# A change to a kernel

A Trainium2 kernel in raw Bass. Each change is traced through the code before it is run; then its result is given, and at the end why.

## The inputs

From the reference program:

~~~python
kernel_name = 'mk_adaln_attn_ffn_d1_seqx_r4_13d50c'
~~~

The reference program's inputs, by name, type and shape:

~~~text
x: float32 [2, 1024, 256]
cond_1024: float32 [2, 256]
mask_SxS_bk0: bool [1024, 1024]
L0_cond_score_w: float32 [256, 1]
L0_cond_score_b: float32 [1]
L0_attn_rms_w: float32 [256]
L0_attn_in_proj: float32 [256, 1024]
L0_attn_conv_w: float32 [512, 4]
L0_attn_conv_b: float32 [512]
L0_attn_x_proj: float32 [512, 48]
L0_attn_dt_w: float32 [16, 512]
L0_attn_dt_b: float32 [512]
L0_attn_A_log: float32 [512, 16]
L0_attn_D: float32 [512]
L0_attn_out_proj: float32 [512, 256]
L0_cond2_Wq: float32 [256, 256]
L0_cond2_Wk: float32 [256, 256]
L0_cond2_Wv: float32 [256, 256]
L0_cond2_Wt: float32 [256, 256]
L0_cond2_Wo: float32 [256, 256]
L0_ffn_w1_w: float32 [1024, 256]
L0_ffn_w1_s: float32 [1024]
L0_ffn_w2_w: float32 [1024, 256]
L0_ffn_w2_s: float32 [1024]
L0_ffn_h1_w: float32 [1024, 1024]
L0_ffn_h1_s: float32 [1024]
L0_ffn_h2_w: float32 [1024, 1024]
L0_ffn_h2_s: float32 [1024]
L0_ffn_w3_w: float32 [256, 1024]
L0_ffn_w3_s: float32 [256]
~~~

## The kernel

This version passes the check below. Parts that the changes do not touch are left out, as marked.

~~~python
import numpy as np
import concourse.bass as bass
from concourse import mybir
from concourse.alu_op_type import AluOpType as ALU
from contextlib import ExitStack
F32 = mybir.dt.float32
BF16 = mybir.dt.bfloat16
U8 = mybir.dt.uint8
I32 = mybir.dt.int32
ACT = mybir.ActivationFunctionType
AX = mybir.AxisListType
P = 128
B, S, DM = 2, 1024, 256
DI, NS, DR, KC = 512, 16, 16, 4
NH, HE = 16, 16
HID = 1024
KD = DM // P
CT = DI // P
T = 512
NT = T // P
HALVES = S // T
NCH = B * HALVES
NG = B * S // P
GB = S // P
KH = HID // P
FLT_MAX = float(np.finfo(np.float32).max)
EPS = 1e-5
VEC = {}
_at = 0
for _name, _n in (("rms_w", KD), ("conv_w", CT * KC), ("conv_b", CT), ("dt_b", CT), ("A_log", CT * NS), ("D", CT),
                  ("score_w", KD), ("cond", KD * B), ("score_b", 1), ("w1_s", KH), ("w2_s", KH), ("h1_s", KH),
                  ("h2_s", KH), ("w3_s", KD)):
    VEC[_name] = (_at, _at + _n)
    _at += _n
NVEC = _at
BROWS = 2
BSLOTS = 5
PIECES = NS // BROWS
def prologue_slots(n):
    return {1: [("T", n, 0), ("T", n, 1)], 2: [("I", n, 0), ("I", n, 1)], 3: [("I", n, 2), ("I", n, 3)],
            4: [("V", n, 0), ("V", n, 1)], 5: [("V", n, 2), ("V", n, 3)], 7: [("X", n, 0), ("Z", n, 0)],
            8: [("XT", n, 0), ("Z", n, 1)], 9: [("Z", n, 2), ("Z", n, 3)], 10: [("D", n, 0), ("D", n, 1)],
            11: [("D", n, 2), ("D", n, 3)]}
def epilogue_slots(e):
    last = 14 if e == 2 else 12
    return {0: [("Y", e, 1), ("Y", e, 3)], 6: [("O", e, 0), ("O", e, 1)],
            last: [("R", e, 0), ("R", e, 1)]}
def attention_jobs(b):
    return [(name, b, 0) for name in ("A", "G", "M", "RR", "S0", "S1", "PT", "YV", "VV", "WO")]
def all_slots():
    head = [("F", 0, 0), ("TP", 0, 0), ("U", 0, 0)]
    head += [("T", 0, k) for k in range(KD)] + [("I", 0, m) for m in range(CT)] + [("V", 0, m) for m in range(CT)]
    head += [("X", 0, 0), ("XT", 0, 0)] + [("D", 0, m) for m in range(CT)]
    beside = {(c, s): [] for c in range(NCH) for s in range(NS)}
    for c in range(NCH):
        if c == 0:
            beside[0, 0] += [("Z", 0, 0), ("Z", 0, 1)]
            beside[0, 1] += [("Z", 0, 2), ("Z", 0, 3)]
        else:
            for s, jobs in epilogue_slots(c - 1).items():
                beside[c, s] += jobs
        if c + 1 < NCH:
            for s, jobs in prologue_slots(c + 1).items():
                beside[c, s] += jobs
    for i, job in enumerate(attention_jobs(0)):
        beside[NCH - 1, 4 + i] += [job]
    tail = []
    for s, jobs in sorted(epilogue_slots(NCH - 1).items()):
        tail += jobs
    tail += attention_jobs(1)
    tail += [("W12", 0, 0), ("FL", 0, 0), ("H1", 0, 0), ("H2", 0, 0), ("W3", 0, 0), ("FB", 0, 0), ("FB", 1, 0)]
    return head, beside, tail
BATCH_STEPS = [f"{x}{i}" for i in range(GB // 2) for x in ("turn_x", "turn_x_out")]
BATCH_STEPS += ["a", "a_out", "g", "g_out", "m", "m_out", "r", "r_out", "s0", "s0_out", "s1", "s1_out"]
BATCH_STEPS += [f"{x}{i}" for i in range(GB // 2) for x in ("v", "v_out")]
TILE_STEPS = ["mask"] + [f"{x}{h}" for h in range(NH) for x in ("row", "add", "max", "neg", "exp", "recip", "norm", "turn", "turn_out", "pv")]
TILE_STEPS += ["o_out", "turn_o", "turn_o_out", "wo", "wo_out", "w12", "w1_out", "w2_out", "silu", "gated", "h1", "h1_out", "gelu1",
               "h2", "h2_out", "gelu2", "w3", "w3_out", "turn_f", "sum"]
HEAD, BESIDE, TAIL = all_slots()
ORDER = HEAD + [job for c in range(NCH) for s in range(NS) for job in BESIDE[c, s]] + TAIL
INDEX = {job: q for q, job in enumerate(ORDER)}
def build(nc, x, w_in, w_out, w_x, w_dt, wq, wqT, wk, wvT, wtT, woT, f1, f2, fh1, fh2, f3, mask, vecs, consts, out):
    ctx = ExitStack()
    with ctx:
        def sb(name, shape, dt=F32):
            return ctx.enter_context(nc.sbuf_tensor(name, shape, dt))
        def sem(name):
            return ctx.enter_context(nc.semaphore(name))
# ... lines 89 to 139 left out
        def v(name):
            lo, hi = VEC[name]
            return vec[:, lo:hi]
        def xi(n):
            return par[n % 2][:, 0, :].rearrange("p (m t) -> p m t", m=CT)
        def delta(n):
            return par[n % 2][:, 1, :].rearrange("p (m t) -> p m t", m=CT)
        def dx(n):
            return par[n % 2][:, 2, :].rearrange("p (m t) -> p m t", m=CT)
        def gate(n):
            return par[n % 2][:, 3, :].rearrange("p (m t) -> p m t", m=CT)
        def xs(n):
            return par[n % 2][:, 1, 0:NT * DM].rearrange("p (i d) -> p i d", i=NT)
        def xnT(n):
            return par[n % 2 if n else 1][:, 1, NT * DM:NT * DM + KD * T].rearrange("p (k t) -> p k t", k=KD)
# ... lines 155 to 182 left out
        dA = ctx.enter_context(nc.psum_tensor("dA", [P, 2, T], F32))
        hT = ctx.enter_context(nc.psum_tensor("hT", [P, 2, DI], F32))
        yacc = ctx.enter_context(nc.psum_tensor("yacc", [P, 2, DI], F32))
        pp = ctx.enter_context(nc.psum_tensor("pp", [P, 2, 512], F32))
        brow = nc.dram_tensor("brow", [NCH, NS, T], F32, kind="Internal").ap()
# ... lines 188 to 198 left out
        sp_ready, delta_ready, dx_ready = sem("sp_ready"), sem("delta_ready"), sem("dx_ready")
# ... lines 200 to 210 left out
        def wait_full(eng, job):
            eng.wait_ge(job_full, INDEX[job] + 1)
        def wait_read(eng, job):
            q = INDEX[job]
            eng.wait_ge(job_free[q % 2], q // 2 + 1)
        def bank(job):
            return pp[:, INDEX[job] % 2, :]
        def freed(job):
            return job_free[INDEX[job] % 2]
        def batch_base(b):
            return b * (len(BATCH_STEPS) + GB * len(TILE_STEPS))
        def step(eng, b, name, i=None):
            if i is None:
                at = batch_base(b) + BATCH_STEPS.index(name)
                if at:
                    eng.wait_ge(chain, at)
            else:
                eng.wait_ge(chain, i * len(TILE_STEPS) + (batch_base(b) + len(BATCH_STEPS) + TILE_STEPS.index(name)))
        class Own:
            def __init__(self, eng, s):
                self.eng, self.s, self.n = eng, s, 0
            def mark(self, ins):
                ins.then_inc(self.s, 1)
                self.n += 1
                return self.n
            def after(self, n=None):
                self.eng.wait_ge(self.s, self.n if n is None else n)
        @block.sync
        def _(sp):
            def load_x(c):
                g = c * NT
                sp.dma_start(xt[:, g:g + NT, :], x[g * P:(g + NT) * P, :].rearrange("(g p) d -> p g d", p=P)).then_inc(s_x[c], 16)
            load_x(0)
            load_x(1)
            sp.dma_start(vec[:, :], vecs).then_inc(s_vec, 16)
            sp.dma_start(con[:, :], consts).then_inc(s_vec, 16)
            sp.dma_start(win, w_in.rearrange("(k p) o -> p k o", p=P)).then_inc(s_w, 16)
            sp.dma_start(wx[:, :, :], w_x.rearrange("(m p) o -> p m o", p=P)).then_inc(s_w, 16)
            sp.dma_start(wdt[:, :], w_dt).then_inc(s_w, 16)
            load_x(2)
            load_x(3)
            for i, w in enumerate((wq, wqT, wk, wvT, woT)):
                sp.dma_start(aw[:, i, :, :], w.rearrange("(k p) o -> p k o", p=P)).then_inc(s_aw, 16)
            sp.dma_start(wt, wtT.rearrange("(k p) o -> p k o", p=P)).then_inc(s_aw, 16)
            sp.dma_start(wo[:, :, :], w_out.rearrange("(m p) o -> p m o", p=P)).then_inc(s_aw, 16)
            sp.dma_start(mrow, mask[0:1, :].to_broadcast([NH, S])).then_inc(s_mrow, 16)
            for n in range(NCH):
                wait_read(sp, ("X", n, 0))
                sp.dma_start(brow[n], dbc[DR:DR + NS, :]).then_inc(brow_out, 16)
                sp.wait_ge(brow_out, 16 * (n + 1))
                for j in range(PIECES):
                    piece = PIECES * n + j
                    if piece >= BSLOTS:
                        sp.wait_ge(bx_ready, 2 * BROWS * (piece - BSLOTS + 1))
                    slot = piece % BSLOTS
                    src = brow[n:n + 1, j * BROWS:(j + 1) * BROWS, :].to_broadcast([P, BROWS, T])
                    sp.dma_start(Bb[:, slot * BROWS:(slot + 1) * BROWS, :], src).then_inc(bb_in[slot], 16)
            wait_full(sp, ("Z", NCH - 1, 3))
            sp.dma_start(W1, f1.rearrange("(k p) o -> p k o", p=P)).then_inc(s_ff1, 16)
            sp.dma_start(W2, f2.rearrange("(k p) o -> p k o", p=P)).then_inc(s_ff2, 16)
            sp.dma_start(W3, f3.rearrange("(k p) o -> p k o", p=P)).then_inc(s_ff3, 16)
            wait_full(sp, ("O", NCH - 2, 1))
            sp.dma_start(H1, fh1.rearrange("(k p) o -> p k o", p=P)).then_inc(s_ffh1, 16)
            sp.wait_ge(hT_ready, NCH * NS * NT)
            sp.dma_start(H2, fh2.rearrange("(k p) o -> p k o", p=P)).then_inc(s_ffh2, 16)
            sp.dma_start(mask_w, mask.bitcast(I32).rearrange("(g p) w -> p g w", p=P)).then_inc(mask_in, 16)
            sp.wait_ge(red_done, 2 * NCH * NS)
            sp.dma_start(mask_0, mask[0:1, :].bitcast(I32).to_broadcast([P, S // 4])).then_inc(mask_in, 16)
            for i in range(2 * B):
                sp.wait_ge(out_ready, i + 1)
                g = i * NT
                sp.dma_start(out[g * P:(g + NT) * P, :].rearrange("(g p) d -> p g d", p=P), outs[:, i // 2, i % 2 * NT:i % 2 * NT + NT, :]).then_inc(out_done, 16)
            sp.wait_ge(out_done, 16 * 2 * B)
            sp.wait_ge(flag_ready, 1)
            with sp.If(sp.value_load(flag_i[0:1, 0:1], min_val=0, max_val=1)):
                for b in range(B):
                    base = batch_base(b) + len(BATCH_STEPS)
                    for i in range(GB):
                        step(sp, b, "mask", i)
                        sp.dma_start(gmask, mask[i * P:(i + 1) * P, :]).then_inc(gmask_in, 16)
                        sp.wait_ge(chain, (i + 1) * len(TILE_STEPS) + base)
                        g = b * GB + i
                        sp.dma_start(out[g * P:(g + 1) * P, :], gout).then_inc(gout_done, 16)
                        sp.wait_ge(gout_done, 16 * (g + 1))
        @block.tensor
        def _(pe):
            mm = nc.tensor.matmul
            def job_F(job, o):
                pe.wait_ge(s_vec, 32)
                for b in range(B):
                    for k in range(KD):
                        c0 = VEC["cond"][0] + k * B + b
                        last = mm(o[:, b:b + 1], vec[:, c0:c0 + 1].to_broadcast([P, P]), v("score_w")[:, k:k + 1], start=k == 0, stop=k == KD - 1)
                return last
            def job_TP(job, o):
                pe.wait_ge(s_aw, 16 * 7)
                cond = v("cond").rearrange("p (k b) -> p k b", k=KD)
                for m in range(KD):
                    for k in range(KD):
                        last = mm(o[:, m * B:(m + 1) * B], wt[:, k, m * P:(m + 1) * P], cond[:, k, :], start=k == 0, stop=k == KD - 1)
                return last
            def job_U(job, o):
                wait_read(pe, ("TP", 0, 0))
                for k in range(KD):
                    for m in range(KD):
                        last = mm(o[:, k * B * NH:(k + 1) * B * NH], aw[:, 0, m, k * P:(k + 1) * P], tpD[:, m, :, :], start=m == 0, stop=m == KD - 1)
                return last
            def job_T(job, o):
                _, n, k = job
                pe.wait_ge(xs_ready, n + 1)
                for i in range(NT):
                    last = nc.tensor.transpose(o[:, i * P:(i + 1) * P], xs(n)[:, i, k * P:(k + 1) * P], ident)
                return last
            def in_proj(n, o, col):
                wait_read(pe, ("T", n, 1))
                for k in range(KD):
                    last = mm(o, win[:, k, col:col + P], xnT(n)[:, k, :], start=k == 0, stop=k == KD - 1)
                return last
            def job_I(job, o):
                _, n, m = job
                if n == 0 and m == 0:
                    wait_read(pe, ("T", n, 0))
                    pe.wait_ge(s_w, 48)
                return in_proj(n, o, m * P)
            def job_Z(job, o):
                _, n, m = job
                return in_proj(n, o, DI + m * P)
            def job_V(job, o):
                _, n, m = job
                wait_read(pe, ("I", n, m))
                pe.wait_ge(halo_ready, n + 1)
                if n == 0 and m == 0:
                    pe.wait_ge(diag_ready, CT * KC + CT)
                for k in range(KC):
                    last = mm(o, dg[:, m, k, :], xr3[:, m, k:k + T], start=k == 0, stop=k == KC - 1)
                return last
            def job_X(job, o):
                _, n, _ = job
                pe.wait_ge(xi_ready, n + 1)
                for m in range(CT):
                    last = mm(o[0:DR + 2 * NS, :], wx[:, m, :], xi(n)[:, m, :], start=m == 0, stop=m == CT - 1)
                return last
            def job_XT(job, o):
                _, n, _ = job
                wait_read(pe, ("X", n, 0))
                w = DR + 2 * NS
                for i in range(NT):
                    last = nc.tensor.transpose(o[:, i * w:(i + 1) * w], dbc[:, i * P:(i + 1) * P], ident[0:w, 0:w])
                return last
            def job_D(job, o):
                _, n, m = job
                wait_read(pe, ("X", n, 0))
                return mm(o, wdt[:, m * P:(m + 1) * P], dbc[0:DR, :], start=True, stop=True)
            def skip(o, e, i, m, first):
                mm(o[:, m * P:(m + 1) * P], diagD[:, m, :], xi(e)[:, m, i * P:(i + 1) * P], start=first, stop=False, skip_group_check=True)
            def add_turned(o, m, src, last):
                return mm(o[:, m * P:(m + 1) * P], src, ident, start=False, stop=last, is_transpose=True, skip_group_check=True)
            def job_Y(job, o):
                _, e, i = job
                pe.wait_ge(mac_done, 2 * (NS * (e + 1) - 1) + i // 2 + 1)
                for m in range(CT):
                    skip(o, e, i, m, m == 0)
                for m in range(CT):
                    last = add_turned(o, m, yTd[:, e % 2, i // 2, m * P:(m + 1) * P], True)
                return last
            def job_O(job, o):
                _, e, j = job
                for i in (1, 3):
                    wait_read(pe, ("Y", e, i))
                pe.wait_ge(gated, 2 * (e + 1))
                for i in range(2):
                    t0 = (2 * j + i) * P
                    for m in range(CT):
                        last = mm(o[:, i * DM:(i + 1) * DM], dx(e)[:, m, t0:t0 + P], wo[:, m, :], start=m == 0, stop=m == CT - 1)
                return last
            def job_R(job, o):
                _, e, j = job
                wait_read(pe, ("O", e, j))
                for k in range(KD):
                    for i in range(2):
                        g = e * NT + 2 * j + i
                        last = nc.tensor.transpose(o[:, (2 * k + i) * P:(2 * k + i + 1) * P], xt[:, g, k * P:(k + 1) * P], ident)
                return last
# ... lines 394 to 404 left out
            def rows_by_heads(b, o, w):
                for k in range(KD):
                    for i in range(GB):
                        last = mm(o[:, k * NH:(k + 1) * NH], xt[:, b * GB + i, k * P:(k + 1) * P], w[:, i, :], start=i == 0, stop=i == GB - 1)
                return last
            def weight_by_heads(o, w, src):
                for m in range(KD):
                    for k in range(KD):
                        last = mm(o[:, m * NH:(m + 1) * NH], aw[:, w, k, m * P:(m + 1) * P], src[:, k, :], start=k == 0, stop=k == KD - 1)
                return last
            def job_G(job, o):
                wait_read(pe, ("A", job[1], 0))
                return rows_by_heads(job[1], o, a_sb)
            def job_M(job, o):
                wait_read(pe, ("G", job[1], 0))
                return weight_by_heads(o, 1, g_sb)
            def job_RR(job, o):
                wait_read(pe, ("M", job[1], 0))
                return weight_by_heads(o, 2, qD)
            def scores(job, o, j):
                wait_read(pe, ("RR", job[1], 0))
                for k in range(KD):
                    last = mm(o[0:NH, :], r_sb[:, k, :], x1T[:, k, j * 512:(j + 1) * 512], start=k == 0, stop=k == KD - 1)
                return last
            def job_S0(job, o):
                return scores(job, o, 0)
            def job_S1(job, o):
                return scores(job, o, 1)
            def job_PT(job, o):
                pe.wait_ge(pn_ready, job[1] + 1)
                for i in range(GB):
                    last = nc.tensor.transpose(o[:, i * NH:(i + 1) * NH], sm[:, i * P:(i + 1) * P], ident[0:NH, 0:NH])
                return last
            def job_YV(job, o):
                wait_read(pe, ("PT", job[1], 0))
                return rows_by_heads(job[1], o, pT)
            def job_VV(job, o):
                wait_read(pe, ("YV", job[1], 0))
                return weight_by_heads(o, 3, yv)
            def job_WO(job, o):
                wait_read(pe, ("VV", job[1], 0))
                for m in range(KD):
                    for k in range(KD):
                        last = mm(o[:, m:m + 1], aw[:, 4, k, m * P:(m + 1) * P], ov[:, k:k + 1], start=k == 0, stop=k == KD - 1)
                return last
            def ffn(o, w, src, outs, ins):
                for m in range(outs):
                    for k in range(ins):
                        last = mm(o[:, m * B:(m + 1) * B], w[:, k, m * P:(m + 1) * P], src[:, k, :], start=k == 0, stop=k == ins - 1)
                return last
            def job_W12(job, o):
                wait_read(pe, ("WO", 0, 0))
                wait_read(pe, ("WO", 1, 0))
                pe.wait_ge(s_ff1, 16)
                ffn(o[:, 0:KH * B], W1, z_sb, KH, KD)
                pe.wait_ge(s_ff2, 16)
                return ffn(o[:, KH * B:2 * KH * B], W2, z_sb, KH, KD)
            def job_FL(job, o):
                pe.wait_ge(flag_row, 1)
                return nc.tensor.transpose(o[0:1, 0:P], flag[:, 0:1], ident)
            def job_H1(job, o):
                pe.wait_ge(f_h, 1)
                pe.wait_ge(s_ffh1, 16)
                return ffn(o, H1, ff[:, 0, :, :], KH, KH)
            def job_H2(job, o):
                pe.wait_ge(f_h, 2)
                pe.wait_ge(s_ffh2, 16)
                return ffn(o, H2, ff[:, 1, :, :], KH, KH)
            def job_W3(job, o):
                pe.wait_ge(f_h, 3)
                pe.wait_ge(s_ff3, 16)
                return ffn(o, W3, ff[:, 0, :, :], KD, KH)
            def job_FB(job, o):
                wait_read(pe, ("W3", 0, 0))
                for k in range(KD):
                    last = nc.tensor.transpose(o[:, k * P:(k + 1) * P], fo[:, k, job[1]:job[1] + 1].to_broadcast([P, P]), ident)
                return last
            jobs = dict(F=job_F, TP=job_TP, U=job_U, T=job_T, I=job_I, Z=job_Z, V=job_V, X=job_X, XT=job_XT, D=job_D, Y=job_Y,
                        O=job_O, R=job_R, A=job_A, G=job_G, M=job_M, RR=job_RR, S0=job_S0, S1=job_S1, PT=job_PT, YV=job_YV,
                        VV=job_VV, WO=job_WO, W12=job_W12, FL=job_FL, H1=job_H1, H2=job_H2, W3=job_W3, FB=job_FB)
            def run(job):
                q = INDEX[job]
                if q >= 2:
                    pe.wait_ge(job_free[q % 2], q // 2)
                jobs[job[0]](job, bank(job)).then_inc(job_full, 1)
            def transposes(n, i):
                if i == 0:
                    pe.wait_ge(scan_done, CT * (n + 1))
                e = 2 * n + i // 2
                if e >= 1:
                    pe.wait_ge(mac_done if i % 2 else mul_done, e)
                for m in range(CT):
                    last = nc.tensor.transpose(hT[:, i % 2, m * P:(m + 1) * P], hb[:, n % 3, m, i * P:(i + 1) * P], ident)
                last.then_inc(hT_ready, 1)
# ... lines 499 to 513 left out
            for b in range(B):
                pe.wait_ge(ss_act, 4 if b == 0 else 12)
                if b == 0:
                    pe.wait_ge(ss_dve, 4)
# ... lines 518 to 550 left out
                def did(ins):
                    ins.then_inc(chain, 1)
# ... lines 553 to 599 left out
                    def layer(dst, w, src, outs_, ins_):
                        for m in range(outs_):
                            for k in range(ins_):
                                last = mm(dst(m), w[:, k, m * P:(m + 1) * P], src[:, k, :], start=k == 0, stop=k == ins_ - 1)
                        return last
                    def in_hT(m):
                        return hT[:, m // 4, (m % 4) * P:(m % 4 + 1) * P]
                    def in_yacc(m):
                        return yacc[:, m // 4, (m % 4) * P:(m % 4 + 1) * P]
                    def in_pp(m):
                        return pp[:, 0, m * P:(m + 1) * P]
# ... lines 611 to 631 left out
        def _(act):
            A = nc.scalar.activation
            own = Own(act, act_own)
            def ev_U(job, o):
                return A(u[:, :, :], o[:, 0:KD * B * NH].rearrange("p (k j) -> p k j", k=KD), ACT.Copy)
            def ev_T(job, o):
                _, n, k = job
                if n == 1:
                    wait_full(act, ("Z", 0, 3))
                return A(xnT(n)[:, k, :], o, ACT.Copy, scale=v("rms_w")[:, k:k + 1])
            def ev_I(job, o):
                _, n, m = job
                if m == 0:
                    if n % HALVES == 0:
                        if n == 0:
                            act.wait_ge(init_done, 1)
                        else:
                            wait_full(act, ("V", n - 1, 3))
                        A(xr3[:, :, 0:KC - 1], zero[:, :, :], ACT.Copy).then_inc(halo_ready, 1)
                    else:
                        wait_full(act, ("V", n - 1, 3))
                        wait_read(act, ("I", n - 1, 3))
# ... lines 654 to 657 left out
            def ev_V(job, o):
                _, n, m = job
                if n >= 2:
                    wait_full(act, ("Y", n - 2, 3))
                    act.wait_ge(red_done, 2 * NS * (n - 1))
                return A(xi(n)[:, m, :], o, ACT.Identity, bias=v("conv_b")[:, m:m + 1])
            def silu(n, both):
                for m in range(CT):
                    wait_read(act, ("V", n, m))
                A(xi(n), xi(n), ACT.Silu).then_inc(xi_ready, 1)
                if both:
                    silu_gate(n - 1)
            def silu_gate(n):
                for m in range(CT):
                    wait_read(act, ("Z", n, m))
                A(gate(n), gate(n), ACT.Silu).then_inc(gate_ready, 1)
            def ev_X(job, o):
                _, n, _ = job
                if n:
                    wait_full(act, ("D", n - 1, 3))
                    act.wait_ge(brow_out, 16 * n)
                return A(dbc[:, :], o[0:DR + 2 * NS, :], ACT.Copy)
            def ev_XT(job, o):
                _, n, _ = job
                if n >= 2:
                    act.wait_ge(mac_done, 2 * NS * (n - 1))
                w = DR + 2 * NS
                return A(CTs[:, n % 2, :, :], o[:, 0:NT * w].rearrange("p (i w) -> p i w", i=NT)[:, :, DR + NS:w], ACT.Copy)
            def ev_Z(job, o):
                _, n, m = job
                if n >= 2:
                    wait_read(act, ("Y", n - 2, 3))
                    wait_read(act, ("Y", n - 2, 1))
                    act.wait_ge(gated, 2 * (n - 1))
                return A(gate(n)[:, m, :], o, ACT.Copy)
            def ev_D(job, o):
                _, n, m = job
                if m == 0:
                    if n:
                        wait_full(act, ("Z", n, 3))
                    if n >= 2:
                        wait_full(act, ("O", n - 2, 1))
                A(delta(n)[:, m, :], o, ACT.Abs, bias=v("dt_b")[:, m:m + 1])
                return A(dx(n)[:, m, :], o, ACT.Relu, bias=v("dt_b")[:, m:m + 1])
            def softplus(n):
                for m in range(CT):
                    wait_read(act, ("D", n, m))
                own.mark(A(delta(n), delta(n), ACT.Exp, scale=-1.0))
                own.after()
                A(delta(n), delta(n), ACT.Ln, bias=1.0).then_inc(sp_ready, 1)
            def ev_R(job, o):
                _, e, j = job
                if e == HALVES:
                    wait_full(act, ("S1", 0, 0))
                if e == 0 and j == 0:
                    act.wait_ge(ss_dve, 4 + GB + 1)
                t0 = (e % HALVES) * T + 2 * j * P
                return A(x1T[:, :, t0:t0 + 2 * P], o.rearrange("p (k t) -> p k t", k=KD), ACT.Copy)
            def ev_A(job, o):
                return A(a_sb[:, :, :], o[:, 0:GB * NH].rearrange("p (i h) -> p i h", i=GB), ACT.Copy)
            def ev_G(job, o):
                return A(g_sb[:, :, :], o[:, 0:KD * NH].rearrange("p (k h) -> p k h", k=KD), ACT.Copy)
            def ev_RR(job, o):
                return A(r_sb[:, :, :], o[:, 0:KD * NH].rearrange("p (k h) -> p k h", k=KD), ACT.Copy, scale=HE ** -0.5)
            def softmax(b):
                act.wait_ge(mx_ready, b + 1)
                A(sm[:, :], sm[:, :], ACT.Exp, bias=st[:, 1:2], accum_out=st[:, 2:3]).then_inc(p_ready, 1)
            def ev_PT(job, o):
                return A(pT[:, :, :], o[:, 0:GB * NH].rearrange("p (i h) -> p i h", i=GB), ACT.Copy)
            def ev_YV(job, o):
                return A(yv[:, :, :], o[:, 0:KD * NH].rearrange("p (k h) -> p k h", k=KD), ACT.Copy)
            def ev_WO(job, o):
                return A(z_sb[:, :, job[1]], o[:, 0:KD], ACT.Copy)
            evs = dict(U=ev_U, T=ev_T, I=ev_I, V=ev_V, X=ev_X, XT=ev_XT, Z=ev_Z, D=ev_D, R=ev_R, A=ev_A, G=ev_G, RR=ev_RR,
                       PT=ev_PT, YV=ev_YV, WO=ev_WO)
            def after_job(job):
                name, n, i = job
                if name == "V" and i == CT - 1:
                    silu(n, n > 0)
                if name == "D" and i == CT - 1:
                    softplus(n)
                if name == "S1":
                    softmax(n)
            def read(job):
                if job[0] in evs:
                    wait_full(act, job)
                    evs[job[0]](job, bank(job)).then_inc(freed(job), 1)
                after_job(job)
            def square(g):
                if g % NT == 0 or (g < GB and g % NT == 1):
                    act.wait_ge(s_x[g // NT], 16)
                A(hb[:, 0, g % CT, 0:DM], xt[:, g, :], ACT.Square, accum_out=ss[:, g:g + 1]).then_inc(ss_act, 1)
            for i, g in enumerate(range(1, GB, 2)):
                if i:
                    act.wait_ge(ss_act, i)
                square(g)
            wait_read(act, ("F", 0, 0))
            A(fr[:, 1, :], fr[:, 0, :], ACT.Exp, scale=-1.0).then_inc(fe_ready, 1)
            def rstd(b):
                act.wait_ge(ss_act, 4 if b == 0 else 12)
                if b == 0:
                    act.wait_ge(ss_dve, 4)
                    act.wait_ge(init_done, 1)
                gs = slice(b * GB, (b + 1) * GB)
                own.mark(A(lnv[:, gs], ss[:, gs], ACT.Ln, bias=eps[:, :], scale=1.0 / DM))
                own.after()
                A(lnv[:, gs], lnv[:, gs], ACT.Exp, scale=-0.5).then_inc(rstd_ready, 1)
            rstd(0)
            act.wait_ge(s_vec, 32)
            A(Aneg[:, :], v("A_log"), ACT.Exp).then_inc(aexp_ready, 1)
            for g in range(GB, 2 * GB):
                act.wait_ge(ss_act, 4 + g - GB)
                square(g)
            rstd(1)
            act.wait_ge(mag_pe, 2)
            for i in range(2):
                A(magrow[:, i * 512:(i + 1) * 512], hT[:, i, :], ACT.Copy).then_inc(mag_act, 1)
            for job in HEAD:
                read(job)
            def exp_step(n, m):
                c, s = n // NS, n % NS
                i = n * CT + m
                if s == 0 and m == 0:
                    act.wait_ge(delta_ready, c + 1)
                if n == 0 and m == 0:
                    act.wait_ge(A_ready, 1)
                if i >= 2:
                    act.wait_ge(scan_done, i - 1)
                A(dA[:, m % 2, :], delta(c)[:, m, :], ACT.Exp, scale=Aneg[:, m * NS + s:m * NS + s + 1]).then_inc(da_ready, 1)
            def mul_step(n, i):
                c, s = n // NS, n % NS
                e = 2 * n + i // 2
                act.wait_ge(hT_ready, NT * n + i + 1)
                if e >= 2:
                    act.wait_ge(red_done, e - 1)
                A(hc[:, e % 2, :], hT[:, 0, :], ACT.Copy, scale=CTs[:, c % 2, i, s:s + 1]).then_inc(mul_done, 1)
            def carry_step(n):
                c, s = n // NS, n % NS
                if c % HALVES == 0:
                    act.wait_ge(scan_done, CT * (n + 1))
                    A(carry[:, s, :], hb[:, n % 3, :, T - 1], ACT.Copy).then_inc(carry_done, 1)
            for c in range(NCH):
                for s in range(NS):
                    n = c * NS + s
                    exp_step(n, 0)
                    exp_step(n, 1)
                    if n:
                        mul_step(n - 1, 0)
                    exp_step(n, 2)
                    exp_step(n, 3)
                    if n:
                        mul_step(n - 1, 2)
                        carry_step(n - 1)
                    for job in BESIDE[c, s]:
                        read(job)
                    if c == NCH - 1 and s == 8:
                        silu_gate(NCH - 1)
            n = NCH * NS
            mul_step(n - 1, 0)
            mul_step(n - 1, 2)
            for job in TAIL:
                read(job)
                if job[0] == "W12":
                    act.wait_ge(f_scaled, 1)
                    A(ff[:, 2, :, :], ff[:, 2, :, :], ACT.Silu).then_inc(f_silu, 1)
                if job[0] in ("H1", "H2"):
                    i = 1 if job[0] == "H1" else 2
                    wait_read(act, job)
                    A(ff[:, i % 2, :, :], ff[:, 2, :, :], ACT.Gelu).then_inc(f_h, 1)
            def general_batch(b):
                def did(ins):
                    ins.then_inc(chain, 1)
# ... lines 830 to 861 left out
            with act.If(act.value_load(flag_i[0:1, 0:1], min_val=0, max_val=1)):
                for b in range(B):
                    general_batch(b)
        @block.gpsimd
        def _(pool):
            nc.gpsimd.memset(eps[:, :], EPS)
            nc.gpsimd.memset(zero[:, :, :], 0.0).then_inc(init_done, 1)
            pool.wait_ge(s_vec, 32)
            for m in range(CT):
                for k in range(KC):
                    nc.gpsimd.tensor_scalar(dg[:, m, k, :], ident, v("conv_w")[:, m * KC + k:m * KC + k + 1], 1.0, ALU.mult, ALU.mult).then_inc(diag_ready, 1)
            for m in range(CT):
                nc.gpsimd.tensor_scalar(diagD[:, m, :], ident, v("D")[:, m:m + 1], 1.0, ALU.mult, ALU.mult).then_inc(diag_ready, 1)
            def input_step(n, pair):
                c, s = n // NS, n % NS
                piece = n // BROWS
                row = (piece % BSLOTS) * BROWS + s % BROWS
                if s % BROWS == 0 and pair == 0:
                    pool.wait_ge(bb_in[piece % BSLOTS], 16 * (piece // BSLOTS + 1))
                if s == 0 and pair == 0:
                    pool.wait_ge(dx_ready, c + 1)
                if n >= 3:
                    pool.wait_ge(hT_ready, NT * (n - 2))
                    if (n - 3) // NS % HALVES == 0:
                        done = (n - 3) // NS // HALVES * NS + (n - 3) % NS + 1
                        pool.wait_ge(carry_done, done)
                ms = slice(2 * pair, 2 * pair + 2)
                nc.gpsimd.tensor_tensor(hb[:, n % 3, ms, :], dx(c)[:, ms, :], Bb[:, row:row + 1, :].to_broadcast([P, 2, T]), ALU.mult).then_inc(bx_ready, 1)
            def dx_step(c):
                pool.wait_ge(delta_ready, c + 1)
                pool.wait_ge(xi_ready, c + 1)
                nc.gpsimd.tensor_tensor(dx(c), delta(c), xi(c), ALU.mult).then_inc(dx_ready, 1)
            dx_step(0)
            for c in range(NCH):
                for s in range(NS):
                    n = c * NS + s
                    input_step(n, 0)
                    input_step(n, 1)
                    if s == 13 and c + 1 < NCH:
                        dx_step(c + 1)
        @block.vector
        def _(dve):
            V = nc.vector
            own = Own(dve, dve_own)
            def rows(c):
                if c >= 2:
                    dve.wait_ge(scan_done, NS * CT * (c - 1))
                for i in range(NT):
                    g = c * NT + i
                    last = V.tensor_scalar(xs(c)[:, i, :], xt[:, g, :], scl[:, g:g + 1], None, ALU.mult)
                last.then_inc(xs_ready, 1)
            def ev_F(job, o):
                return V.tensor_scalar(fr[:, 0, :], o[:, 0:B], v("score_b"), None, ALU.add)
            def ev_TP(job, o):
                tp = o[:, 0:KD * B].rearrange("p (m b) -> p m b", m=KD)
                return V.tensor_tensor(tpD[:, :, :, :], bm[:, :, None, :].to_broadcast([P, KD, B, NH]), tp[:, :, :, None].to_broadcast([P, KD, B, NH]), ALU.mult)
            def gate_tile(e, i, o):
                dve.wait_ge(gate_ready, e + 1)
                t0 = slice(i * P, (i + 1) * P)
                return V.tensor_tensor(dx(e)[:, :, t0], o.rearrange("p (m t) -> p m t", m=CT), gate(e)[:, :, t0], ALU.mult)
            def gate_even(e):
                for i in (0, 2):
                    dve.wait_ge(red_done, 2 * (NS * (e + 1) - 1) + i // 2 + 1)
                    gate_tile(e, i, yacc[:, i // 2, :]).then_inc(gated, 1)
            def ev_Y(job, o):
                return gate_tile(job[1], job[2], o)
            def ev_O(job, o):
                _, e, j = job
                for i in range(2):
                    g = e * NT + 2 * j + i
                    last = V.scalar_tensor_tensor(xt[:, g, :], xt[:, g, :], keep1[:, g:g + 1], o[:, i * DM:(i + 1) * DM], ALU.mult, ALU.add)
                return last
            def ev_M(job, o):
                return V.tensor_tensor(qD[:, :, :], o[:, 0:KD * NH].rearrange("p (m h) -> p m h", m=KD), bm, ALU.mult)
            def ev_S0(job, o):
                if job[1]:
                    wait_full(dve, ("PT", 0, 0))
                return V.tensor_tensor(sm[:, 0:512], o[0:NH, :], negm[:, 0:512], ALU.add)
            def ev_S1(job, o):
                return V.tensor_tensor(sm[:, 512:1024], o[0:NH, :], negm[:, 512:1024], ALU.add)
            def softmax(b):
                wait_read(dve, ("S0", b, 0))
                wait_read(dve, ("S1", b, 0))
                own.mark(V.reduce_max(st[:, 0:1], sm[:, :], AX.X))
                own.after()
                V.tensor_scalar(st[:, 1:2], st[:, 0:1], -1.0, None, ALU.mult).then_inc(mx_ready, 1)
                dve.wait_ge(p_ready, b + 1)
                own.mark(V.reciprocal(st[:, 3:4], st[:, 2:3]))
                own.after()
                V.tensor_scalar(sm[:, :], sm[:, :], st[:, 3:4], None, ALU.mult).then_inc(pn_ready, 1)
            def ev_VV(job, o):
                own.mark(V.tensor_tensor(ovj[:, :, :], o[:, 0:KD * NH].rearrange("p (m h) -> p m h", m=KD), bm, ALU.mult))
                own.after()
                return V.reduce_sum(ov[:, :], ovj[:, :, :], AX.X)
            def scaled(dst, o, name, n):
                return V.tensor_tensor(dst, o.rearrange("p (m b) -> p m b", b=B), v(name)[:, :, None].to_broadcast([P, n, B]), ALU.mult)
            def ev_W12(job, o):
                w = KH * B
                scaled(ff[:, 2, :, :], o[:, 0:w], "w1_s", KH).then_inc(f_scaled, 1)
                scaled(ff[:, 3, :, :], o[:, w:2 * w], "w2_s", KH).then_inc(freed(job), 1)
                dve.wait_ge(f_silu, 1)
                wait_read(dve, job)
                V.tensor_tensor(ff[:, 0, :, :], ff[:, 2, :, :], ff[:, 3, :, :], ALU.mult).then_inc(f_h, 1)
                return None
            def ev_H(job, o):
                i = 1 if job[0] == "H1" else 2
                dve.wait_ge(f_h, i)
                return scaled(ff[:, 2, :, :], o[:, 0:KH * B], "h1_s" if i == 1 else "h2_s", KH)
            def ev_W3(job, o):
                return scaled(fo[:, :, :], o[:, 0:KD * B], "w3_s", KD)
            def ev_FB(job, o):
                b = job[1]
                for j in range(2):
                    g = b * GB + j * NT
                    V.tensor_tensor(outs[:, b, j * NT:(j + 1) * NT, :], xt[:, g:g + NT, :], o[:, None, 0:DM].to_broadcast([P, NT, DM]), ALU.add).then_inc(out_ready, 1)
                return None
            def compare_rows():
                dve.wait_ge(mask_in, 32)
                m3 = mask_w.rearrange("p (g w) -> p g w", g=GB)
                own.mark(V.tensor_tensor(m3, m3, mask_0[:, None, :].to_broadcast([P, GB, S // 4]), ALU.bitwise_xor))
                own.after()
                V.reduce_max(flag[:, 0:1], mask_w, AX.X).then_inc(flag_row, 1)
            def ev_FL(job, o):
                own.mark(V.reduce_max(flag[0:1, 1:2], o[0:1, 0:P], AX.X))
                own.after()
                own.mark(V.tensor_scalar(flag[0:1, 1:2], flag[0:1, 1:2], 1.0, None, ALU.min))
                own.after()
                return V.tensor_copy(flag_i[:, :], flag[0:1, 1:2])
            evs = dict(F=ev_F, TP=ev_TP, Y=ev_Y, O=ev_O, M=ev_M, S0=ev_S0, S1=ev_S1, VV=ev_VV, W12=ev_W12, H1=ev_H, H2=ev_H, W3=ev_W3, FB=ev_FB, FL=ev_FL)
            def read(job):
                if job[0] in evs:
                    wait_full(dve, job)
                    last = evs[job[0]](job, bank(job))
                    if last is not None:
                        last.then_inc(freed(job), 1)
                if job[0] == "S1":
                    softmax(job[1])
                if job == ("VV", 1, 0):
                    compare_rows()
# ... lines 1001 to 1012 left out
            def count(g, rows_, scratch):
                return V.tensor_scalar(scratch, rows_, ss[:, g:g + 1], None, ALU.is_gt, ALU.add, accum_out=cnt[:, g:g + 1])
            def kept(gs, b):
                own.mark(V.tensor_scalar(keep[:, gs], cnt[:, gs], 1.0, fr[:, 2, b:b + 1], ALU.add, ALU.is_le))
                own.after()
                V.tensor_scalar(keep1[:, gs], keep[:, gs], 1.0, None, ALU.add)
                own.mark(V.tensor_tensor(scl[:, gs], keep[:, gs], lnv[:, gs], ALU.mult))
                own.after()
# ... lines 1021 to 1023 left out
            for g in range(NT):
                if g:
                    own.after()
                own.mark(count(g, rows0, junk[:, 0:S]))
            dve.wait_ge(rstd_ready, 1)
            own.after()
            kept(slice(0, NT), 0)
            rows(0)
            for g in range(NT, GB):
                own.after()
                own.mark(count(g, rows0, junk[:, 0:S]))
            own.after()
            kept(slice(NT, GB), 0)
            dve.wait_ge(aexp_ready, 1)
            V.tensor_scalar(Aneg[:, :], Aneg[:, :], -1.0, None, ALU.mult).then_inc(A_ready, 1)
            read(("TP", 0, 0))
            dve.wait_ge(s_mrow, 16)
            V.tensor_scalar(negm[:, :], mrow, -1.0, FLT_MAX, ALU.add, ALU.mult)
            dve.wait_ge(ss_act, 12)
            dve.wait_ge(mag_act, 2)
            for g in range(GB, 2 * GB):
                own.after()
                own.mark(count(g, magrow, junk[:, 0:S]))
            dve.wait_ge(rstd_ready, 2)
            own.after()
            kept(slice(GB, 2 * GB), 1)
            V.tensor_copy(fr[:, 3, :], cnt[:, 14:16]).then_inc(ss_dve, GB + 1)
            def delta_step(c):
                dve.wait_ge(sp_ready, c + 1)
                V.tensor_tensor(delta(c), delta(c), dx(c), ALU.add).then_inc(delta_ready, 1)
            def scan_step(n, m):
                c, s = n // NS, n % NS
                i = n * CT + m
                dve.wait_ge(da_ready, i + 1)
                if m % 2 == 0:
                    dve.wait_ge(bx_ready, 2 * n + m // 2 + 1)
                if c % HALVES:
                    if m == 0:
                        dve.wait_ge(carry_done, c // HALVES * NS + s + 1)
                    start = carry[:, s, m:m + 1]
                else:
                    start = 0.0
                V.tensor_tensor_scan(hb[:, n % 3, m, :], dA[:, m % 2, :], hb[:, n % 3, m, :], start, ALU.mult, ALU.add).then_inc(scan_done, 1)
            def mac_step(n, i):
                c, s = n // NS, n % NS
                e = 2 * n + i // 2
                dve.wait_ge(hT_ready, NT * n + i + 1)
                dst = yTd[:, c % 2, i // 2, :]
                src, cs = hT[:, 1, :], CTs[:, c % 2, i, s:s + 1]
                if s == 0:
                    if c >= 2 and i == 1:
                        wait_full(dve, ("Y", c - 2, 3))
                    V.tensor_scalar(dst, src, cs, None, ALU.mult).then_inc(mac_done, 1)
                else:
                    dve.wait_ge(mac_done, e - 1)
                    V.scalar_tensor_tensor(dst, src, cs, dst, ALU.mult, ALU.add).then_inc(mac_done, 1)
            delta_step(0)
            for c in range(NCH):
                for s in range(NS):
                    n = c * NS + s
                    scan_step(n, 0)
                    scan_step(n, 1)
                    if n:
                        mac_step(n - 1, 1)
                    scan_step(n, 2)
                    scan_step(n, 3)
                    if n:
                        mac_step(n - 1, 3)
                    if s == 0:
                        if c:
                            gate_even(c - 1)
                        if c + 1 < NCH:
                            rows(c + 1)
                    for job in BESIDE[c, s]:
                        read(job)
                    if s == 12 and c + 1 < NCH:
                        delta_step(c + 1)
            n = NCH * NS
            mac_step(n - 1, 1)
            mac_step(n - 1, 3)
            gate_even(NCH - 1)
            for job in TAIL:
                read(job)
            def general_batch(b):
                def did(ins):
                    ins.then_inc(chain, 1)
                step(dve, b, "m_out")
                did(ev_M(None, pp[:, 0, :]))
                with dve.Fori(0, GB) as t:
                    step(dve, b, "mask", t)
                    dve.wait_ge(gmask_in, (t + (b * GB + 1)) * 16)
                    did(V.tensor_scalar(gadd, gmask, -1.0, FLT_MAX, ALU.add, ALU.mult))
                    for h in range(NH):
                        step(dve, b, f"add{h}", t)
                        did(V.tensor_tensor(gsc, hT[:, :, :].rearrange("p a s -> p (a s)"), gadd, ALU.add))
                        step(dve, b, f"max{h}", t)
                        did(V.reduce_max(gst[:, 0:1], gsc, AX.X))
                        step(dve, b, f"neg{h}", t)
                        did(V.tensor_scalar(gst[:, 1:2], gst[:, 0:1], -1.0, None, ALU.mult))
                        step(dve, b, f"recip{h}", t)
                        did(V.reciprocal(gst[:, 3:4], gst[:, 2:3]))
                        step(dve, b, f"norm{h}", t)
                        did(V.tensor_scalar(gsc, gsc, gst[:, 3:4], None, ALU.mult))
                    step(dve, b, "o_out", t)
                    did(V.tensor_copy(go, dA[:, 0, 0:DM]))
                    def by_row(dst, src, name, n):
                        return V.tensor_tensor(dst, src, v(name)[:, :, None].to_broadcast([P, n, P]), ALU.mult)
                    hT3 = hT[:, :, :].rearrange("p a (m t) -> p (a m) t", m=4)
                    yacc3 = yacc[:, :, :].rearrange("p a (m t) -> p (a m) t", m=4)
# ... lines 1133 to 1152 left out
_OUT = [B, S, DM]
def layout(i):
    def parts(name, a):
        a = np.asarray(a)
        n = a.shape[0] // P
        return a.reshape((n, P) + a.shape[1:]).swapaxes(0, 1).reshape(P, -1)
# ... lines 1159 to 1176 left out
def kernel(**inputs):
# ... lines 1178 to 1181 left out
    for n, a in enumerate(layout(inputs)):
        a = np.ascontiguousarray(a)
        arrays[f"in_{n}"] = a
        args.append(nc.dram_tensor(f"in_{n}", a.shape, mybir.dt.from_np(a.dtype), kind="ExternalInput").ap())
    out = nc.dram_tensor("out_0", [B * S, DM], F32, kind="ExternalOutput").ap()
# ... lines 1187 to 1190 left out
~~~

## The check

Each version is built for the chip and then run in the instruction-level simulator with its race detector on. The run must end, and the outputs must be finite and agree with the reference within bounds. A version can fail by a data race, a semaphore race, a deadlock, NaN or inf, wrong values, a read of memory that it has not written, or a refusal by the build. The simulator fills memory that was never written with NaN and refuses most reads of bytes that still belong to an earlier tile.

## Change 1, to the kernel above

~~~diff
--- before.py
+++ after.py
@@ -37,14 +37,11 @@
 BSLOTS = 5
 PIECES = NS // BROWS
 def prologue_slots(n):
-    return {1: [("T", n, 0), ("T", n, 1)], 2: [("I", n, 0), ("I", n, 1)], 3: [("I", n, 2), ("I", n, 3)],
-            4: [("V", n, 0), ("V", n, 1)], 5: [("V", n, 2), ("V", n, 3)], 7: [("X", n, 0), ("Z", n, 0)],
-            8: [("XT", n, 0), ("Z", n, 1)], 9: [("Z", n, 2), ("Z", n, 3)], 10: [("D", n, 0), ("D", n, 1)],
-            11: [("D", n, 2), ("D", n, 3)]}
+    return {1: [("T", n, 0), ("T", n, 1)], 2: [("I", n, 0)], 3: [("I", n, 1), ("I", n, 2)], 4: [("I", n, 3), ("V", n, 0)],
+            5: [("V", n, 1)], 6: [("V", n, 2)], 7: [("V", n, 3)], 8: [("Z", n, 0), ("Z", n, 1)],
+            9: [("Z", n, 2), ("Z", n, 3)], 10: [("X", n, 0)], 11: [("XT", n, 0), ("D", n, 0), ("D", n, 1)], 12: [("D", n, 2), ("D", n, 3)]}
 def epilogue_slots(e):
-    last = 14 if e == 2 else 12
-    return {0: [("Y", e, 1), ("Y", e, 3)], 6: [("O", e, 0), ("O", e, 1)],
-            last: [("R", e, 0), ("R", e, 1)]}
+    return {0: [("Y", e, 1), ("Y", e, 3)], 1: [("O", e, 0)], 2: [("O", e, 1)], 14 if e == NCH - 2 else 3: [("R", e, 0), ("R", e, 1)]}
 def attention_jobs(b):
     return [(name, b, 0) for name in ("A", "G", "M", "RR", "S0", "S1", "PT", "YV", "VV", "WO")]
 def all_slots():
@@ -667,6 +664,7 @@
                 A(xi(n), xi(n), ACT.Silu).then_inc(xi_ready, 1)
                 if both:
                     silu_gate(n - 1)
+                act.preload_act_table_set("natural_log_exp_and_others")
             def silu_gate(n):
                 for m in range(CT):
                     wait_read(act, ("Z", n, m))
@@ -699,12 +697,13 @@
                         wait_full(act, ("O", n - 2, 1))
                 A(delta(n)[:, m, :], o, ACT.Abs, bias=v("dt_b")[:, m:m + 1])
                 return A(dx(n)[:, m, :], o, ACT.Relu, bias=v("dt_b")[:, m:m + 1])
-            def softplus(n):
-                for m in range(CT):
+            def softplus(n, pair):
+                ms = slice(2 * pair, 2 * pair + 2)
+                for m in (2 * pair, 2 * pair + 1):
                     wait_read(act, ("D", n, m))
-                own.mark(A(delta(n), delta(n), ACT.Exp, scale=-1.0))
+                own.mark(A(delta(n)[:, ms, :], delta(n)[:, ms, :], ACT.Exp, scale=-1.0))
                 own.after()
-                A(delta(n), delta(n), ACT.Ln, bias=1.0).then_inc(sp_ready, 1)
+                A(delta(n)[:, ms, :], delta(n)[:, ms, :], ACT.Ln, bias=1.0).then_inc(sp_ready, 1)
             def ev_R(job, o):
                 _, e, j = job
                 if e == HALVES:
@@ -734,8 +733,8 @@
                 name, n, i = job
                 if name == "V" and i == CT - 1:
                     silu(n, n > 0)
-                if name == "D" and i == CT - 1:
-                    softplus(n)
+                if name == "D" and i % 2:
+                    softplus(n, i // 2)
                 if name == "S1":
                     softmax(n)
             def read(job):
@@ -743,6 +742,9 @@
                     wait_full(act, job)
                     evs[job[0]](job, bank(job)).then_inc(freed(job), 1)
                 after_job(job)
+            def exp_ln_table():
+                act.preload_act_table_set("natural_log_exp_and_others")
+            exp_ln_table()
             def square(g):
                 if g % NT == 0 or (g < GB and g % NT == 1):
                     act.wait_ge(s_x[g // NT], 16)
@@ -777,8 +779,8 @@
             def exp_step(n, m):
                 c, s = n // NS, n % NS
                 i = n * CT + m
-                if s == 0 and m == 0:
-                    act.wait_ge(delta_ready, c + 1)
+                if s == 0 and m % 2 == 0:
+                    act.wait_ge(delta_ready, 2 * c + m // 2 + 1)
                 if n == 0 and m == 0:
                     act.wait_ge(A_ready, 1)
                 if i >= 2:
@@ -812,6 +814,7 @@
                         read(job)
                     if c == NCH - 1 and s == 8:
                         silu_gate(NCH - 1)
+                        exp_ln_table()
             n = NCH * NS
             mul_step(n - 1, 0)
             mul_step(n - 1, 2)
@@ -878,8 +881,8 @@
                 row = (piece % BSLOTS) * BROWS + s % BROWS
                 if s % BROWS == 0 and pair == 0:
                     pool.wait_ge(bb_in[piece % BSLOTS], 16 * (piece // BSLOTS + 1))
-                if s == 0 and pair == 0:
-                    pool.wait_ge(dx_ready, c + 1)
+                if s == 0:
+                    pool.wait_ge(dx_ready, 2 * c + pair + 1)
                 if n >= 3:
                     pool.wait_ge(hT_ready, NT * (n - 2))
                     if (n - 3) // NS % HALVES == 0:
@@ -887,18 +890,20 @@
                         pool.wait_ge(carry_done, done)
                 ms = slice(2 * pair, 2 * pair + 2)
                 nc.gpsimd.tensor_tensor(hb[:, n % 3, ms, :], dx(c)[:, ms, :], Bb[:, row:row + 1, :].to_broadcast([P, 2, T]), ALU.mult).then_inc(bx_ready, 1)
-            def dx_step(c):
-                pool.wait_ge(delta_ready, c + 1)
+            def dx_step(c, pair):
+                pool.wait_ge(delta_ready, 2 * c + pair + 1)
                 pool.wait_ge(xi_ready, c + 1)
-                nc.gpsimd.tensor_tensor(dx(c), delta(c), xi(c), ALU.mult).then_inc(dx_ready, 1)
-            dx_step(0)
+                ms = slice(2 * pair, 2 * pair + 2)
+                nc.gpsimd.tensor_tensor(dx(c)[:, ms, :], delta(c)[:, ms, :], xi(c)[:, ms, :], ALU.mult).then_inc(dx_ready, 1)
+            dx_step(0, 0)
+            dx_step(0, 1)
             for c in range(NCH):
                 for s in range(NS):
                     n = c * NS + s
                     input_step(n, 0)
                     input_step(n, 1)
-                    if s == 13 and c + 1 < NCH:
-                        dx_step(c + 1)
+                    if s in (13, 14) and c + 1 < NCH:
+                        dx_step(c + 1, s - 13)
         @block.vector
         def _(dve):
             V = nc.vector
@@ -1048,9 +1053,10 @@
             own.after()
             kept(slice(GB, 2 * GB), 1)
             V.tensor_copy(fr[:, 3, :], cnt[:, 14:16]).then_inc(ss_dve, GB + 1)
-            def delta_step(c):
-                dve.wait_ge(sp_ready, c + 1)
-                V.tensor_tensor(delta(c), delta(c), dx(c), ALU.add).then_inc(delta_ready, 1)
+            def delta_step(c, pair):
+                dve.wait_ge(sp_ready, 2 * c + pair + 1)
+                ms = slice(2 * pair, 2 * pair + 2)
+                V.tensor_tensor(delta(c)[:, ms, :], delta(c)[:, ms, :], dx(c)[:, ms, :], ALU.add).then_inc(delta_ready, 1)
             def scan_step(n, m):
                 c, s = n // NS, n % NS
                 i = n * CT + m
@@ -1077,7 +1083,8 @@
                 else:
                     dve.wait_ge(mac_done, e - 1)
                     V.scalar_tensor_tensor(dst, src, cs, dst, ALU.mult, ALU.add).then_inc(mac_done, 1)
-            delta_step(0)
+            delta_step(0, 0)
+            delta_step(0, 1)
             for c in range(NCH):
                 for s in range(NS):
                     n = c * NS + s
@@ -1096,8 +1103,8 @@
                             rows(c + 1)
                     for job in BESIDE[c, s]:
                         read(job)
-                    if s == 12 and c + 1 < NCH:
-                        delta_step(c + 1)
+                    if s in (11, 12) and c + 1 < NCH:
+                        delta_step(c + 1, s - 11)
             n = NCH * NS
             mac_step(n - 1, 1)
             mac_step(n - 1, 3)
~~~

### Trace

1. The diff in order.
 - `prologue_slots`: Z moves ahead of X and XT, V spreads over slots 4 to 7, X goes to 10, XT/D0/D1 to 11, D2/D3 to 12. `ORDER`, `INDEX` and the `pp` bank parities change.
 - `epilogue_slots`: O goes to slots 1 and 2, R to 3 (14 for e=2).
 - `silu`, `exp_ln_table`: ScalarE preloads of `natural_log_exp_and_others`.
 - `softplus`, `delta_step`, `dx_step`: split by channel pair, so `sp_ready`, `delta_ready` and `dx_ready` count two per chunk.
 - `exp_step`, `input_step`: new thresholds on those counts.
 - Pool places `dx_step` at s=13,14; VectorE places `delta_step` at s=11,12.

2. Bank rotation. PE, ScalarE and VectorE walk the same `ORDER`, and `bank(job)` is `INDEX[job] % 2`. `run` waits `job_free[q % 2] >= q // 2`, so job q starts only after q-2 was read. `wait_read` asks `q // 2 + 1`. Each listed job still appears once: T×2, I×4, V×4, Z×4, X, XT, D×4 per prologue, and Y×2, O×2, R×2 per epilogue. The counts stay exact, and the two banks never hold three jobs.

3. Prologue dependences. V(n,0) now follows I(n,3) in slot 4; it needs `wait_read(pe, ("I", n, m))` and `halo_ready`, both earlier. X in slot 10 waits `xi_ready >= n+1`, given by `silu` after V(n,3) in slot 7. XT and D wait for the read of X. `ev_D` waits `wait_full(act, ("Z", n, 3))` before overwriting delta, which shares `par[n % 2][:, 1]` with `xnT(n)`; Z3 is in slot 9. `ev_Z` for n=2 waits `gated >= 2` and both Y(0) reads, all from slot 0 of chunk 1. Order agrees everywhere.

4. Could W1, W2 or W3 now land on weights still needed, since X(3) follows Z(3,3)? SP's loop for n=3 first executes `wait_read(sp, ("X", n, 0))`, and only after that loop does it reach `wait_full(sp, ("Z", NCH - 1, 3))`. X(3) has therefore been read before any of these loads. V precedes X through `xi_ready`; D was already after Z before the change.

5. Does X at slot 10 starve the B rows? `ev_X` waits `brow_out >= 16*n`; SP issues that DMA for n-1 before its pieces of n-1. Pieces wait `bx_ready` of older pieces only: piece 8 needs `bx_ready >= 16`, steps 0 to 3. Pool then waits `bb_in`. It costs time but forms no cycle.

6. O at slot 1. `job_O` waits for reads of Y(e,1), Y(e,3) and `gated >= 2*(e+1)`. VectorE runs `gate_even(c-1)` and reads Y at s=0. Could PE be stuck before the reduce that `gate_even` needs? The reduce placement is left out. However, T in slot 1 already waited `xs_ready`, which `rows(c+1)` gives after `gate_even` in VectorE's program, so PE could already wait at slot 1 for that result. Chunk 3 has no T, but O0 merely takes that place there. `ev_O` rewrites `xt` of chunk e; PE's `job_T` waited for the `xs_ready` of `rows(e)`, and PE waited for the squares by `ss_act` and `ss_dve` before the rest of HEAD, so the `job_full` that VectorE waits for covers both.

7. R at slot 3. `job_R` waits the read of O(e,j), from slots 1 and 2. For e=0, `ev_R` keeps the wait `ss_dve >= 13`, met before the main loop. For e=2 the slot is 14, after S1 in slot 9 of chunk 3, so `wait_full(act, ("S1", 0, 0))` is reachable. For e=3 the tail runs Y, O0, O1, R0, R1, then batch 1's attention.
 H1 now loads after O(2,1) in slot 2. Its destination is in left-out lines, but if it is chunk 2's `par[0]`, O(2,1) follows all gates, Y reads and `dx(2)` reads.

8. Split softplus, numerically. For n=0: D1 read, then pair 0 does Exp, `own.after()`, Ln, giving `sp_ready` 1; pair 1 gives 2. For n=3 the values are 7 and 8. `delta_step(3,1)` waits 2*3+1+1 = 8. `delta_ready` likewise reaches 8, `dx_ready` 8. `exp_step` at s=0 waits 2c+1 for m=0 and 2c+2 for m=2; channels 1 and 3 follow. `input_step` waits 2c+1 for pair 0 and 2c+2 for pair 1. Slices `0:2` and `2:4` match `(2*pair, 2*pair+1)`.
 One engine increments each of these semaphores, so no foreign increment can meet a wait.

9. Buffer order in a pair. ScalarE writes Abs into delta and Relu into dx; Exp waits for D reads, Ln waits for `act_own`. The Skill says ScalarE is strict FIFO, but visibility here rests on semaphores: the Relu's increment of `freed(job)` covers the earlier Abs as before. VectorE adds dx after `sp_ready`; Pool overwrites dx only after `delta_ready`. ScalarE's later pair touches disjoint columns. Each pair is ordered.

10. Can `delta_step(c+1,0)` at s=11 hang, with D0 and D1 in that same slot? VectorE has finished scans of n and macs of n-1. ScalarE's `exp_step(n,3)` needs `scan_done >= 4n+2`, met. `mul_step(n-1,2)` needs transposes 0 to 2 of n-1; i=3 needs mac(n-1,1), done. PE's place inside step n is hidden, so this asks whether PE reaches slot-11 jobs without mac(n). The passing version answers: at S1 in slot 9, VectorE's `softmax` waits `p_ready` from ScalarE's same-slot work after the same-slot PE job. XT, D0 and D1 only need frees from ScalarE. The identical argument covers s=12.

11. Pool at s=13 and 14 waits `delta_ready` from s=11 and 12, while VectorE there needs only `bx_ready` of steps already issued or issued just before. At s=14, `dx_step(c+1,1)` comes before the next chunk's inputs. No loop closes.

12. Gate. `silu_gate(n-1)` moves to slot 7 of chunk n-1, before `gate_even(n-1)` in chunk n. `silu_gate(3)` stays at s=8. `gate_ready` still reaches 4.

13. Table preload. The Skill says that set holds both exp and ln and that cheap fillers are in every set; Silu and Gelu still get loads placed by the compiler. The preload writes no tensor. Whether the builder accepts the method is not printed, and nothing shown contradicts it.

14. Nothing found fails. The riskiest new access is VectorE's `delta_step(c+1,0)` in the same slot as its producers, closed by `sp_ready >= 2*c+pair+1` with producers that need no later VectorE work. The remaining doubt lies in hidden PE order and the preload call. Forecast: it should pass.

Verdict before the run: it passes the check (chance of passing: 86 in 100).

### Result

The version passed the check.

## Why change 1 passed

A near version deadlocked:

~~~text
DeadlockException: Deadlock detected!
simulate(): machine quiescent with 11 timeline(s) still parked — deadlock:
  Core 0: ACT waits for PE, PE waits for ACT.
  The program has branches, so an instruction said to be still to come may never run.
  Core 0: ACT is stuck at I-5471 (Activation, kernel.py:700): job_full (Sem120) is 63 and must be >= 67. PE I-1431 (Matmult, kernel.py:362) would add 1, but comes 1 instruction after I-1430, where PE is stuck; 70 more instructions would add to it.
[cut]
~~~

From that version to this one:

~~~diff
--- before.py
+++ after.py
@@ -38,11 +38,9 @@
 PIECES = NS // BROWS
 def prologue_slots(n):
-    return {1: [("T", n, 0), ("T", n, 1), ("I", n, 0)], 2: [("I", n, 1), ("I", n, 2)], 3: [("I", n, 3), ("V", n, 0)],
-            4: [("V", n, 1)], 5: [("V", n, 2)], 6: [("V", n, 3)], 7: [("Z", n, 0), ("Z", n, 1)], 8: [("Z", n, 2), ("Z", n, 3)],
-            9: [("X", n, 0)], 10: [("XT", n, 0), ("D", n, 0), ("D", n, 1)], 11: [("D", n, 2), ("D", n, 3)]}
+    return {1: [("T", n, 0), ("T", n, 1)], 2: [("I", n, 0)], 3: [("I", n, 1), ("I", n, 2)], 4: [("I", n, 3), ("V", n, 0)],
+            5: [("V", n, 1)], 6: [("V", n, 2)], 7: [("V", n, 3)], 8: [("Z", n, 0), ("Z", n, 1)],
+            9: [("Z", n, 2), ("Z", n, 3)], 10: [("X", n, 0)], 11: [("XT", n, 0), ("D", n, 0), ("D", n, 1)], 12: [("D", n, 2), ("D", n, 3)]}
 def epilogue_slots(e):
-    if e == NCH - 2:
-        return {0: [("Y", e, 1), ("Y", e, 3)], 1: [("O", e, 0)], 2: [("O", e, 1)], 15: [("R", e, 0), ("R", e, 1)]}
-    return {0: [("Y", e, 1), ("Y", e, 3)], 12: [("O", e, 0)], 13: [("O", e, 1)], 14: [("R", e, 0), ("R", e, 1)]}
+    return {0: [("Y", e, 1), ("Y", e, 3)], 1: [("O", e, 0)], 2: [("O", e, 1)], 14 if e == NCH - 2 else 3: [("R", e, 0), ("R", e, 1)]}
 def attention_jobs(b):
     return [(name, b, 0) for name in ("A", "G", "M", "RR", "S0", "S1", "PT", "YV", "VV", "WO")]
~~~

The easiest place to break is the order of O against D. `ev_D` at m=0 runs `wait_full(act, ("O", n - 2, 1))` for n>=2, because `job_O` reads `dx(n-2)`, whose buffer `dx(n)` reuses. Since `beside` puts epilogue n-2 and prologue n in the same chunk n-1, their order there matters: O(n-2,1) must be full before D(n,0) is read, and a lower INDEX in `ORDER` gives that.

In the near version, D(2,0) sits in slot 10 of chunk 1 and O(0,1) in slot 13. HEAD is 19 jobs and chunk 0 adds 24, so Y takes 43 and 44, D(2,0) to D(2,3) take 61 to 64, O(0,0) 65 and O(0,1) 66. The message's 67 is INDEX 66 + 1, and its 63 means D(2,1) was the last finished job. The `Abs` in `ev_D` waits for O(0,1). PE, about to run D(2,2), likely waits `job_free[1] >= 31`, which needs the read of D(2,0). The printed part of the message names no semaphore for PE, but "PE waits for ACT" and the next Matmult, `job_D`, fit.

The passing version places `1: [("O", e, 0)], 2: [("O", e, 1)]`: O(0,1) is INDEX 48 and D(2,0) 65. D(3,0) and O(1,1) have the same slots in chunk 2. The kernel before the change had O in slot 6 and D in 10. The rule comes from the code; the message confirms it.

The trace in hindsight. No step tests the wait that decides the case. Step 3 gives for `ev_D` only `wait_full(act, ("Z", n, 3))` and ends "Order agrees everywhere"; step 6 examines what O needs, not which job needs O. The pass was reached through other checks.

Step 5 is false: "piece 8 needs `bx_ready >= 16`, steps 0 to 3". Pool adds two per step, so 16 means steps 0 to 7, which are pieces 0 to 3.

Step 11 is false as worded: "VectorE there needs only `bx_ready`". `scan_step` also waits `da_ready`, and `carry_done` when `c % HALVES`; `mac_step` waits `hT_ready`.

Steps 6, 7, 10 and 13 leaned on left-out lines or a guess. The pass settles, for this build and simulator, the PE order and the preload call; a chip run is not run.

To carry over. When jobs of a shared in-order job list change slots, list every `wait_full` and `wait_read` inside the reading engines' functions too, and check that each other job they name has a lower INDEX than the job whose read waits for it.
